# A change to a kernel

A Trainium2 kernel in raw Bass. Each change is traced through the code before it is run; then its result is given, and at the end why.

## The inputs

From the reference program:

~~~python
kernel_name = 'mk_adj_resnorm_d2_adj_r2_f76ee5'
~~~

The reference program's inputs, by name, type and shape:

~~~text
x: float32 [16, 512, 128]
adj: float32 [16, 512, 512]
nodemask: float32 [16, 512]
L0_gnn_weight: float32 [5, 128, 128]
L0_gnn_w_ih: float32 [384, 128]
L0_gnn_w_hh: float32 [384, 128]
L0_gnn_b_ih: float32 [384]
L0_gnn_b_hh: float32 [384]
L1_gnn_W1: float32 [5, 128, 256]
L1_gnn_b1: float32 [5, 256]
L1_gnn_W2: float32 [5, 256, 128]
L1_gnn_b2: float32 [5, 128]
L1_gnn_fusion_w: float32 [5]
~~~

## The kernel

This version passes the check below. Parts that the changes do not touch are left out, as marked.

~~~python
from contextlib import ExitStack
from math import e as EULER
import concourse.bass as bass
from concourse import mybir
ALU = mybir.AluOpType
ACT = mybir.ActivationFunctionType
AX_X = mybir.AxisListType.X
F32 = mybir.dt.float32
F16 = mybir.dt.float16
F8 = mybir.dt.float8e4
U32 = mybir.dt.uint32
P = 128
B, N, D = 16, 512, 128
L = 5
NI = N // P
K = B * L
GROUPS = [list(range(25)), [0, 1, 2, 3, 4, 5, 6, 7, 8], [0, 9, 10, 11, 12, 13, 14],
          [6, 7, 8, 12, 13, 14], [3, 4, 5, 9, 10, 11]]
G = len(GROUPS)
HID = 256
NH = HID // P
Q = 4
S = P // Q
NC = B // Q
EPS = 1e-5
WARM_UP = 6
WSCALE = 1024.0
# ... lines 28 to 44 left out
LAYER = [GRAPH[:t].count(g) for t, g in enumerate(GRAPH)]
# ... lines 46 to 63 left out
TAIL = NC - 1
SLOT = [Q * sum(len(m) for m in GROUPS[1:g]) for g in range(1, G + 1)]
# ... lines 66 to 71 left out
BATCH_EA = {n: i + 1 for i, n in enumerate(("selt", "A01", "A2", "B0a", "B0b", "B1a", "B1b", "Sa", "Sb",
                                            "Ta", "Tb", "Db"))}
BATCH_GP = {n: i + 1 for i, n in enumerate(("zero", "sel", "ge", "le", "br", "bda", "row"))}
EARLY = K - 2
assert E0 == Q * TAIL
COLS_OF = [slice(S if t >= K - Q else 0, N) for t in range(K)]
# ... lines 78 to 83 stand in the diff
    for name, at in BATCH_AT.items():
        if at == (k, half):
            return name
# ... lines 87 to 95 left out
def graph_net_kernel(nc, x, adj, nodemask, weight, w_ih, w_hh, b_ih, b_hh, W1, b1, W2, b2, fusion_w, out):
    ctx = ExitStack()
    with ctx:
        def sb(name, shape, dt):
            return ctx.enter_context(nc.sbuf_tensor(name, shape, dt))
        def pb(name, shape):
            return ctx.enter_context(nc.psum_tensor(name, shape, F32))
        def sem(name):
            return ctx.enter_context(nc.semaphore(name))
# ... lines 105 to 111 left out
        AG = sb("AG", [P, 2, 2, N], F16)
        Y = sb("Y", [P, 4, NI, D], F32)
# ... lines 114 to 118 left out
        WC = sb("WC", [P, L, 2, 3, D], F16)
# ... lines 120 to 122 left out
        IDF = sb("IDF", [P, P], F32)
        I32 = sb("I32", [P, S], F32)
        rows_m, rows_i, rows_h, rows_1 = 0, B * NI, B * NI + 3, B * NI + 6
        ROWS = sb("ROWS", [rows_1 + G * NH, P], F32)
# ... lines 127 to 134 left out
        MV = sb("MV", [P, 4 + NC, NI, 2], F32)
        VE = sb("VE", [P, 4 + NC, NI + 1], F32)
        RS = sb("RS", [P, 4 + NC, NI + 1], F32)
# ... lines 138 to 143 stand in the diff
        CMT = sb("CMT", [P, G, S], F32)
        FW = sb("FW", [P, G], F32)
        FX = sb("FX", [P, G], F32)
        EC = sb("EC", [P, G], F32)
        FS = sb("FS", [P, 4], F32)
        MS = sb("MS", [P, G], F32)
        DEG = sb("DEG", [P, 3, G * NC], F32)
# ... lines 151 to 157 stand in the diff
        ZO = sb("ZO", [P, D], F32)
        scr = BD[:, :, :, :, :].rearrange("p g c q s -> p (g c q s)")
        WI = scr[:, 0:3 * D].rearrange("p (g e) -> p g e", g=3)
# ... lines 161 to 175 left out
        pZ = pb("pZ", [P, N])
# ... lines 177 to 189 left out
        AGE = as_flat[:, 7 * D:8 * D].bitcast(F16).rearrange("p (h q n) -> p h q n", h=2, q=Q)
# ... lines 191 to 203 left out
        GM = as_part(848, PACK)
        BR = as_part(976, PACK)
# ... lines 206 to 210 left out
        LAST_BANKS = [pA2[:, 1, :], pC, pA2[:, 0, :], pC, pA2[:, 1, :], pR, pZ]
        LAST_PARTS = [slice(0, 3), slice(3, G)]
# ... lines 213 to 225 left out
        ld_g = sem("ld_g")
        st_y = [sem(f"st_y{i}") for i in range(4)]
        st_z = sem("st_z")
# ... lines 229 to 249 left out
        b2_v = sem("b2_v")
        chain = sem("chain")
        deg_v = sem("deg_v")
        BD_STEPS = 4 + Q
        bd_p = sem("bd_p")
# ... lines 255 to 266 left out
        z_mm = sem("z_mm")
        in_mm = sem("in_mm")
        sig_r = sem("sig_r")
        sig_z = sem("sig_z")
# ... lines 271 to 281 left out
        f_ym = sem("f_ym")
        f_y = sem("f_y")
        f_st = sem("f_st")
# ... lines 285 to 290 stand in the diff
        f_on = sem("f_on")
        f_dn = sem("f_dn")
        f_dv = sem("f_dv")
        c_mm = sem("c_mm")
        c_ea = sem("c_ea")
# ... lines 296 to 303 left out
        z_v = sem("z_v")
        z_p = sem("z_p")
        z_o = sem("z_o")
# ... lines 307 to 325 left out
        def _(sp):
            def load_x(b):
                if b >= 3:
                    sp.wait_ge(nat_lo, b - 2)
                    sp.wait_ge(x_t, b - 2)
                sp.dma_start(XS[:, b % 3, :, :], x[b, :, :].rearrange("(i p) d -> p i d", p=P)).then_inc(ld_x[b % 3], 16)
            def load_a(b):
                sp.dma_start(AS[:, b % 3, :, :], adj[b, :, :].rearrange("(i p) n -> p i n", p=P)).then_inc(ld_a[b % 3], 16)
            def transpose(t):
                b = GRAPH[t]
                if LAYER[t] == 0:
                    sp.wait_ge(nat_lo, b + 1)
# ... lines 338 to 340 left out
                else:
                    sp.wait_ge(ag_mm, t - 1)
                    if LAYER[t - 2] == 0 and t >= 4:
                        sp.wait_ge(turn[t % 2], 16 * ((t - 2) // 2))
                    sp.wait_ge(h_lo, KEPT[PREV[t]])
# ... lines 346 to 348 left out
            def turn_back(b):
                sp.wait_ge(h_lo, KEPT[FINAL[b]])
                if b < 4:
                    sp.wait_ge(bd_p, BD_STEPS - 1)
                else:
                    sp.wait_ge(st_y[b % 4], 32 * (b // 4))
# ... lines 355 to 366 stand in the diff
                sp.wait_ge(g_zo, 1)
                sp.dma_start(out[Q * c:Q * c + Q, 0:S, :], FUB[:, c, :]).then_inc(st_z, 16)
            sp.dma_start(WHS, w_hh.rearrange("(g c) d -> c g d", c=P)).then_inc(ld_wh, 16)
            sp.dma_start(WI, w_ih.rearrange("(g c) d -> c g d", c=P)).then_inc(ld_wi, 16)
            sp.dma_start(WL[:, 0, :], weight[0, :, :]).then_inc(ld_wi, 16)
            for i in range(NI):
                sp.dma_start(AS[:, 0, i, :], adj[0, i * P:(i + 1) * P, :]).then_inc(ld_a0[i], 16)
            sp.wait_ge(ld_wi, 32)
# ... lines 375 to 379 left out
            sp.dma_start(WL[:, 1:L, :], weight[1:L, :, :].rearrange("l d e -> d l e")).then_inc(ld_wl, 16)
# ... lines 381 to 387 left out
                        store_y(b)
            for b in range(B - 4):
                if FINAL[b] + SCALED[b] + 5 >= K:
# ... lines 391 to 397 stand in the diff
            sp.wait_ge(st_z, 16 * NC)
        @block.gpsimd
        def _(pool):
            g_ = nc.gpsimd
            g_.memset(IDF[:, :], 0.0).then_inc(ident, 1)
            pool.wait_ge(ident, 1)
            g_.affine_select(out=IDF[:, :], in_=IDF[:, :], compare_op=ALU.not_equal, fill=1.0,
                             base=0, pattern=[[-1, P]], channel_multiplier=1).then_inc(ident, 1)
# ... lines 406 to 411 stand in the diff
                for run in runs_of(members):
                    last = g_.memset(CM[:, g, run[0]:run[-1] + 1], 1.0)
            last.then_inc(masks0, 1)
# ... lines 415 to 419 left out
            def first_state(t):
# ... lines 421 to 426 left out
                g_.tensor_tensor(H[:, b, :], HT[:, b, 0, :], HT[:, b, 1, :], ALU.add).then_inc(hm, 1)
            def kept_share(k):
# ... lines 429 to 433 left out
                pool.wait_ge(sig_z, k + 1)
                cs = COLS_OF[k]
                g_.tensor_tensor(ZH[:, cs], Z[:, cs], H[:, b, cs], ALU.mult).then_inc(zh_p, 1)
            def halves(b):
# ... lines 438 to 440 left out
                g_.tensor_tensor(YM[:, :, :], y_halves(b)[:, 0], y_halves(b)[:, 1], ALU.add).then_inc(f_sum, 1)
# ... lines 442 to 445 left out
            def residual(b):
                pool.wait_ge(f_ym, b + 1)
                if b >= 4:
                    pool.wait_ge(st_y[b % 4], 32 * (b // 4))
                pool.wait_ge(ld_xr[b % 3], 16 * (b // 3 + 1))
                g_.tensor_tensor(Y[:, b % 4, :, :], YM[:, :, :], XR[:, b % 3, :, :], ALU.add).then_inc(f_y, 1)
            def inverse_root(b):
                w = b % 4
                if b >= 4:
                    pool.wait_ge(f_on, b - 3)
                if b < E0:
                    pool.wait_ge(f_mv, b + 1)
                    g_.tensor_scalar(VE[:, w, 0:NI], MV[:, w, :, 1], 1.0 + EPS, EPS * EPS, ALU.mult, ALU.add)
                    g_.tensor_scalar(VE[:, w, NI:NI + 1], MV[:, w, 0:1, 1], EPS, None, ALU.add).then_inc(f_sc, 1)
                    pool.wait_ge(f_sc, 3 * b + 1)
                    g_.tensor_tensor(RS[:, w, :], VE[:, w, :], NHALF[:, 0:NI + 1], ALU.pow).then_inc(f_sc, 1)
                    pool.wait_ge(f_sc, 3 * b + 2)
                    g_.tensor_tensor(VE[:, w, 0:NI], MV[:, w, :, 0], RS[:, w, 0:NI], ALU.mult)
                    g_.tensor_tensor(VE[:, w, NI:NI + 1], MV[:, w, 0:1, 0], RS[:, w, NI:NI + 1], ALU.mult).then_inc(f_sc, 1)
                    pool.wait_ge(f_sc, 3 * b + 3)
                    g_.tensor_scalar(NB[:, w, :], VE[:, w, :], -1.0, None, ALU.mult).then_inc(f_nb, 1)
# ... lines 467 to 475 stand in the diff
            def prepare_batch(k):
                at = [sum(len(m) for m in GROUPS[1:g]) for g in range(1, G + 1)]
                if k == 55:
# ... lines 479 to 496 left out
                elif 59 <= k < 61:
# ... lines 498 to 503 left out
                    if g == G - 1:
                        last.then_inc(g_gp, 1)
                        pool.wait_ge(g_gp, BATCH_GP["bda"])
                        rows = BD[:, 0, 0:TAIL, :, 0:len(GROUPS[0])].rearrange("p c q n -> p (c q) n")
                        g_.tensor_scalar(rows, rows, IDF[:, BIAS_ROW:BIAS_ROW + 1], None, ALU.add).then_inc(g_gp, 1)
                elif k == 57:
                    for g in range(1, G):
                        part = GM[:, SLOT[g - 1]:SLOT[g]]
# ... lines 512 to 515 left out
                    for g in range(1, G):
                        part = GM[:, SLOT[g - 1]:SLOT[g]]
# ... lines 518 to 520 left out
                    for g in range(1, G):
                        part = BR[:, SLOT[g - 1]:SLOT[g]]
# ... lines 523 to 526 left out
            def early_messages(k):
# ... lines 528 to 531 left out
                g_.tensor_copy(AGE[:, :, GRAPH[k] - E0, :], AG[:, k % 2, :, 0:S]).then_inc(e_ag, 1)
            def early_share():
                pool.wait_ge(e_z, 1)
                g_.tensor_tensor(ZHE.rearrange("p (q n) -> p q n", q=Q), ZE.rearrange("p (q n) -> p q n", q=Q),
                                 HP, ALU.mult).then_inc(e_zh, 1)
            def early_root():
                pool.wait_ge(e_var, 3)
# ... lines 539 to 545 stand in the diff
                last.then_inc(f_dn, 1)
            links = [0]
            def link(ins):
                links[0] += 1
                ins.then_inc(bd_p, 1)
                pool.wait_ge(bd_p, links[0])
            def prepare(k):
                if k == 6:
                    pool.wait_ge(fw_x, 1)
                    g_.tensor_tensor(FW[:, :], EC[:, :], FX[:, :], ALU.pow).then_inc(fw_p, 1)
# ... lines 556 to 559 left out
                elif 8 <= k < 8 + G:
                    g = k - 8
                    if g == 0:
                        pool.wait_ge(ld_c, 16 * Q)
# ... lines 564 to 567 left out
                elif k == 13:
                    pool.wait_ge(cols_v, 2)
                    ins = g_.tensor_tensor(AMF, AMF, I32[:, None, :].to_broadcast([P, G * NC, S]), ALU.add)
# ... lines 571 to 584 left out
                elif 19 <= k < 19 + Q:
                    rows = slice(S * (k - 19), S * (k - 19) + S)
# ... lines 587 to 604 left out
            for k in range(2, K):
# ... lines 606 to 630 left out
                for b in range(B):
                    if k == FINAL[b] + TURNED[b] and b < B - 2:
                        residual(b)
                    if k == FINAL[b] + SCALED[b] - 1 and b < E0:
                        inverse_root(b)
                prepare(k)
# ... lines 637 to 647 stand in the diff
            tr = nc.tensor.transpose
            pe.wait_ge(ident, 2)
            for _ in range(WARM_UP):
                mm(pHN[:, 0:P], IDF[:, :], IDF[:, :], start=True, stop=True)
# ... lines 652 to 656 left out
            def merge(l, bank):
                mm(bank[:, 0:3 * D], WLT[:, l, :], WIT, start=True, stop=True).then_inc(wc_mm, 1)
            def aggregate(k):
# ... lines 660 to 666 left out
                for i in range(NI):
# ... lines 668 to 671 left out
                    for h in range(2):
                        last = mm(pA2[:, k % 2, :], NAT[:, k % 2, h, i, :], A8[:, b, i, :],
                                  start=(h == 0 and i == 0), stop=(h == 1 and i == NI - 1))
                last.then_inc(ag_mm, 1)
            def split_product(bank, w_hi, w_lo, v_hi, v_lo, start, stop):
# ... lines 677 to 683 stand in the diff
                if k < 2:
                    pe.wait_ge(x_hi, k + 1)
                    pe.wait_ge(x_lo, k + 1)
                elif LAYER[k] == 0:
                    pe.wait_ge(turn[k % 2], 16 * (k // 2))
# ... lines 689 to 698 stand in the diff
            def first_gates_of_state():
                hi, lo = HT[:, 0, 0, :], HT[:, 0, 1, :]
# ... lines 701 to 712 left out
                split_product(pZ[:, :], WH[:, 0, 1, :], WH[:, 1, 1, :], hi, lo, True, False)
            def gates_of_messages(k):
                l, cs = LAYER[k], COLS_OF[k]
                ag = [AG[:, k % 2, h, cs] for h in range(2)]
                wc = [[WC[:, l, h, g, :] for g in range(3)] for h in range(2)]
                if k == NEW_LAYER[l]:
# ... lines 719 to 731 stand in the diff
                for i in range(NI):
                    for h in range(2):
                        last = mm(AGC, NAT[:, (K - 1) % 2, h, i, :], A8[:, B - 1, i, 0:S],
                                  start=(h == 0 and i == 0), stop=(h == 1 and i == NI - 1))
                last.then_inc(e_ac, 1)
            def early_gates():
                ht = [HT[:, E0:E0 + Q, h, 0:S] for h in range(2)]
                ag = [AGE[:, h, :, :] for h in range(2)]
                wh = [[WH[:, h, g, :] for g in range(3)] for h in range(2)]
                wc = [[WC[:, L - 1, h, g, :] for g in range(3)] for h in range(2)]
# ... lines 742 to 746 left out
                pe.wait_ge(e_ag, Q - 1)
# ... lines 748 to 752 left out
                product(banks[2], wc, 1, ag, False, True).then_inc(e_mm, 1)
                product(banks[3], wc, 2, ag, True, True).then_inc(e_mm, 1)
            def early_back():
                pe.wait_ge(e_h, 2)
                tr(pA2[:, 0, 0:P], HE, IDF[:, :]).then_inc(e_tr, 1)
            def back(b):
                pe.wait_ge(h_v, FINAL[b] + 1)
                if b == BY_DMA:
                    pe.wait_ge(g_dv, 1)
                if b == E0:
                    pe.wait_ge(g_fu, 2)
                if b == B - 1:
                    pe.wait_ge(t_v, K)
                elif b > BY_DMA:
                    pe.wait_ge(f_ym, b)
                for i in range(NI):
                    last = tr(BACK_BANKS[b][:, i * P:(i + 1) * P], H[:, b, i * P:(i + 1) * P], IDF[:, :])
                last.then_inc(f_mm, 1)
            def conv_a(c, bank):
                pe.wait_ge(ag_lo, K)
                pe.wait_ge(e_x, 1)
# ... lines 774 to 808 stand in the diff
                if stage == "prep":
                    pe.wait_ge(g_gp, BATCH_GP["bda"])
                    pe.wait_ge(ld_g, 64)
                    tr(pC[:, 0:P], SEL, IDF[:, :])
                    tr(pC[:, P:P + G], ROWS[0:G, :], IDF[0:G, 0:G]).then_inc(g_mm, 1)
                    mm(short, SEL, BDA[:, :, P:WIDE], start=True, stop=True).then_inc(g_mm, 1)
                elif stage == "A01":
                    pe.wait_ge(f_x1, 2 * Q)
# ... lines 817 to 821 left out
                elif stage == "A2":
                    pe.wait_ge(f_x1, TAIL * Q)
                    pe.wait_ge(g_ea, BATCH_EA["A01"])
                    mm(pC[:, 0:WIDE], X1[:, 2, :], BDA[:, 2, :], start=True, stop=True).then_inc(g_mm, 1)
                elif stage in ("B0", "B1"):
                    h = int(stage[1])
                    pe.wait_ge(g_ea, BATCH_EA["B0a" if h else "A2"])
                    mm(wide[0], W1S[:, 0, h * P:(h + 1) * P], YTB[:, :, 0:P], start=True, stop=True).then_inc(g_mm, 1)
                    if h == 0:
                        pe.wait_ge(f_ym, E0)
# ... lines 832 to 869 left out
            def between(k):
                if k == 2:
                    pe.wait_ge(ld_wl, 16)
                    pe.wait_ge(cols_v, 1)
                    for l in range(1, L):
                        last = tr(pC[:, (l - 1) * D:l * D], WL[:, l, :], IDF[:, :])
                    last.then_inc(wl_t, 1)
                if 3 <= k < L + 2:
                    l = k - 2
                    if l == 1:
                        pe.wait_ge(wl_v, 1)
                    else:
                        pe.wait_ge(wc_lo, l - 1)
                    merge(l, pF if l % 2 else pC)
            def first_messages():
                pe.wait_ge(ld_r, 16 * 4)
                rows = ROWS.shape[0]
# ... lines 887 to 898 left out
            tr(pIN[:, 3 * D:4 * D], WL[:, 0, :], IDF[:, :]).then_inc(wi_t, 1)
# ... lines 900 to 903 left out
            for k in range(1, K):
# ... lines 905 to 916 left out
                between(k)
                if at := batch_stage(k, 1):
                    batch(at)
                if k == EARLY - 1:
                    early_aggregate()
                    back(E0)
# ... lines 923 to 952 stand in the diff
            conv_sum(range(3, G), FUT)
        @block.scalar
        def _(act):
            fn = nc.scalar.activation
# ... lines 957 to 961 left out
            def load_weights(k):
                if k == 3:
                    act.dma_start(FW[:, :], fusion_w.partition_broadcast(P)).then_inc(ld_f, 16)
                if 4 <= k < 4 + Q:
                    q = k - 4
# ... lines 967 to 973 stand in the diff
                    act.dma_start(W1S[:, :, :], W1.rearrange("g d e -> d g e")).then_inc(ld_g, 16)
                if k == 18:
                    act.dma_start(W2S[:, :, :, :], W2.rearrange("g (j h) e -> h g j e", j=NH)).then_inc(ld_g, 16)
                if k == EARLY - 12:
                    act.wait_ge(a_cast, 2 * (B - 1))
                    act.dma_start(XE, x[E0:E0 + Q, 0:S, :]).then_inc(ld_e, 16)
# ... lines 980 to 989 left out
            def natural_hi(t):
# ... lines 991 to 996 left out
                fn(NAT[:, t % 2, 0, :, :], XS[:, b % 3, :, :], ACT.Copy).then_inc(nat_hi, 1)
# ... lines 998 to 1000 left out
            def merged_hi(l, bank):
                act.wait_ge(wc_mm, l + 1)
                fn(WC[:, l, 0, :, :].rearrange("p g d -> p (g d)"), bank[:, 0:3 * D], ACT.Copy,
                   scale=WSCALE).then_inc(wc_hi, 1)
# ... lines 1005 to 1012 left out
            def reset_gate(k):
# ... lines 1014 to 1016 left out
                cs = COLS_OF[k]
                fn(R[:, cs], pR[:, cs], ACT.Sigmoid, bias=BRZ[:, 0:1], scale=UNSCALE).then_inc(sig_r, 1)
            def update_gate(k):
                act.wait_ge(z_mm, k + 1)
# ... lines 1021 to 1023 left out
                cs = COLS_OF[k]
                fn(Z[:, cs], pZ[:, cs], ACT.Sigmoid, bias=BRZ[:, 1:2], scale=UNSCALE).then_inc(sig_z, 1)
            def new_gate(k):
                act.wait_ge(u_v, k + 1)
                cs = COLS_OF[k]
                fn(pIN[:, cs], T[:, cs], ACT.Tanh, bias=BI[:, 2:3], scale=UNSCALE).then_inc(n_a, 1)
# ... lines 1030 to 1035 left out
            def early_hi():
                act.wait_ge(e_ac, 1)
                fn(AGE[:, 0, Q - 1, :], AGC, ACT.Copy).then_inc(e_hi, 1)
            def early_gate(out, bank, bias, done):
                act.wait_ge(e_mm, 1)
                fn(out, bank, ACT.Sigmoid, bias=bias, scale=UNSCALE).then_inc(done, 1)
            def early_new():
                act.wait_ge(e_t, 2)
# ... lines 1044 to 1050 stand in the diff
                       bias=NB[0:S, w, NI:NI + 1], scale=RS[0:S, w, NI:NI + 1]).then_inc(f_x1, 1)
                    blocks = list(blocks)[1:] + [0]
                for i in blocks:
                    if b < E0 and i == 0:
                        act.wait_ge(f_x1, b + 1)
                    last = fn(Y[:, w, i, :], Y[:, w, i, :], ACT.Identity,
                              bias=NB[:, w, i:i + 1], scale=RS[:, w, i:i + 1])
                last.then_inc(f_on, 1)
            def read_a(c, bank):
                act.wait_ge(c_mm, 1)
                fn(YT[:, :], bank[:, 0:COL[G]], ACT.Copy).then_inc(c_ea, 1)
            def read_b(part, bank):
                act.wait_ge(c_mm, 2 + part)
                act.wait_ge(zero_p, 1)
                groups = LAST_PARTS[part]
                n = COL[groups.stop] - COL[groups.start]
                for g in range(groups.start, groups.stop):
                    for h in range(NH):
                        at = h * n + COL[g] - COL[groups.start]
                        last = fn(H1[:, h, g, :].rearrange("p (q n) -> p q n", n=S)[:, :, 0:ROWS_OF[g]],
# ... lines 1071 to 1076 stand in the diff
                if stage == "prep":
                    act.wait_ge(g_mm, BATCH_MM["selt"])
                    fn(SELT, pC[:, 0:P], ACT.Copy).then_inc(g_ea, 1)
                elif stage == "A01":
                    act.wait_ge(g_mm, BATCH_MM["A01"])
                    fn(YTB[:, 0:2, :].rearrange("p c x -> p (c x)"), pC[:, 0:2 * WIDE], ACT.Copy).then_inc(g_ea, 1)
                elif stage == "A2":
                    act.wait_ge(g_mm, BATCH_MM["A2"])
                    fn(YTB[:, 2, :], pC[:, 0:WIDE], ACT.Copy).then_inc(g_ea, 1)
                elif stage in ("B0", "B1"):
# ... lines 1087 to 1089 left out
                    fn(H1B[:, h, :, 0:P], wide[0], ACT.Relu, bias=B1[:, 0, h:h + 1]).then_inc(g_ea, 1)
# ... lines 1091 to 1094 left out
                elif stage == "S":
# ... lines 1096 to 1098 left out
                    fn(STB[:, :, 0:P].rearrange("p c (q n) -> p c q n", q=Q)[:, :, :, 0:n],
                       wide[0].rearrange("p c (q n) -> p c q n", q=Q)[:, :, :, 0:n], ACT.Copy).then_inc(g_ea, 1)
# ... lines 1101 to 1120 left out
            fn(WH[:, 0, :, :].rearrange("p g d -> p (g d)"), pA2[:, 1, 0:3 * D], ACT.Copy,
               scale=WSCALE).then_inc(wh_hi, 1)
# ... lines 1123 to 1135 left out
            for k in range(1, K):
# ... lines 1137 to 1161 left out
                if k == EARLY + 1:
                    read_a(TAIL, LAST_BANKS[0])
                    read_b(0, LAST_BANKS[1])
                reset_gate(k)
                update_gate(k)
                if k == 1:
# ... lines 1168 to 1173 stand in the diff
                if k == EARLY - 1:
                    early_gate(RE, pRE, BRZ[:, 0:1], e_r)
# ... lines 1176 to 1195 stand in the diff
        def _(dve):
            v = nc.vector
            links = [0]
            def link(ins):
                links[0] += 1
                ins.then_inc(chain, 1)
                dve.wait_ge(chain, links[0])
# ... lines 1203 to 1224 left out
            def candidate(k):
                cs = COLS_OF[k]
# ... lines 1227 to 1232 left out
            def new_state(k):
                cs = COLS_OF[k]
# ... lines 1235 to 1257 left out
            def early_stats():
# ... lines 1259 to 1267 left out
                v.tensor_scalar(VE[:, 4 + TAIL, 1:2], MV[:, 4 + TAIL, 1:2, 1], EPS, None, ALU.add).then_inc(e_var, 1)
            def early_x():
                dve.wait_ge(e_rs, 1)
                v.tensor_scalar(X1[:, TAIL, :], YE, MV[:, 4 + TAIL, 1, 0:1], RS[:, 4 + TAIL, 1:2],
                                ALU.subtract, ALU.mult).then_inc(e_x, 1)
            def masked(b):
# ... lines 1274 to 1280 left out
                v.tensor_tensor(YM[:, :, :], src, MASK[:, b, :].unsqueeze(2).to_broadcast([P, NI, D]), ALU.mult).then_inc(f_ym, 1)
            def stats_of_rows(b):
                dve.wait_ge(f_y, b + 1)
                for i in range(NI):
                    last = v.bn_stats(ST[:, i, :], Y[:, b % 4, i, :])
                last.then_inc(f_st, 1)
            def variances(b):
                w = b % 4
                dve.wait_ge(f_st, b + 1)
                if b >= 4:
                    dve.wait_ge(f_nb, b - 3)
# ... lines 1292 to 1301 stand in the diff
                stats_of_rows(b)
                variances(b)
            def scales(b):
                w = b % 4
# ... lines 1306 to 1313 stand in the diff
                last.then_inc(f_dv, 1)
            def masked_residual(b):
                dve.wait_ge(f_mm, b - BY_DMA + 1)
                dve.wait_ge(st_y[b % 4], 32 * (b // 4))
# ... lines 1318 to 1323 left out
            def softmax_shift():
                dve.wait_ge(ld_f, 16)
                link(v.tensor_reduce(FS[:, 1:2], FW[:, :], AX_X, ALU.max))
                v.tensor_scalar(FX[:, :], FW[:, :], FS[:, 1:2], None, ALU.subtract).then_inc(fw_x, 1)
# ... lines 1328 to 1332 left out
            def sum_degrees():
# ... lines 1334 to 1337 left out
                link(v.tensor_scalar(DG[1], DG[2], -1.0, 1.0, ALU.mult, ALU.add))
                link(v.transpose(CMT[:, :, :].bitcast(U32).rearrange("p g s -> p (g s)"),
                                 CM[:, :, :].bitcast(U32).rearrange("p g s -> p (g s)")))
                v.tensor_tensor(DG[2].rearrange("p (g c) -> p g c", g=G), DG[1].rearrange("p (g c) -> p g c", g=G),
                                CMT[:, :, 0:1].to_broadcast([P, G, NC]), ALU.mult).then_inc(deg_v, 1)
            def transpose_adjacency():
# ... lines 1344 to 1356 stand in the diff
                    v.tensor_copy(WLT[:, 1:L, :].rearrange("p l d -> p (l d)"), pC[:, :]).then_inc(wl_v, 1)
                if 3 <= k < L + 2:
                    merged_lo(k - 2, pF if (k - 2) % 2 else pC)
                if k == 3:
                    for q in range(Q):
                        v.tensor_copy(ONE[S * q:S * q + S, 1:2], MASK[0:S, E0 + q, 0:1])
# ... lines 1363 to 1367 left out
                elif k == 8:
                    softmax_scale()
                elif k == 14:
                    sum_degrees()
                elif k == 17:
# ... lines 1373 to 1378 stand in the diff
                dve.wait_ge(g_gp, BATCH_GP["br"])
                blocks = BDD[:, :, 0:PACK]
                v.tensor_tensor(blocks, pF[:, 0:TAIL * PACK].rearrange("p (c x) -> p c x", c=TAIL),
                                GM[:, None, :].to_broadcast([P, TAIL, PACK]), ALU.mult)
                v.tensor_scalar(STB[:, :, BIAS_ROW], pC[:, P:P + 1].to_broadcast([P, TAIL]), FW[:, 0:1], None, ALU.mult)
                link(v.tensor_tensor(STB[:, :, WIDE:WIDE + G - 1],
                                     pC[:, None, P + 1:P + G].to_broadcast([P, TAIL, G - 1]),
                                     FW[:, None, 1:G].to_broadcast([P, TAIL, G - 1]), ALU.mult))
                v.tensor_tensor(blocks, blocks, BR[:, None, :].to_broadcast([P, TAIL, PACK]), ALU.add).then_inc(g_dv, 1)
            def batch_first():
                dve.wait_ge(g_mm, BATCH_MM["Da"])
                v.scalar_tensor_tensor(out=FUB[:, :, :], in0=wide[0], scalar=0.0, in1=X1[:, 0:TAIL, :],
                                       op0=ALU.max, op1=ALU.add).then_inc(g_fu, 1)
            def batch_sum():
                dve.wait_ge(g_mm, BATCH_MM["sum"])
                dve.wait_ge(g_fu, 1)
                v.tensor_tensor(FUB[:, :, :], wide[1], FUB[:, :, :], ALU.add).then_inc(g_fu, 1)
# ... lines 1396 to 1404 left out
                v.tensor_scalar(VE[:, 4:4 + TAIL, 0], MV[:, 4:4 + TAIL, 0, 1], EPS, None, ALU.add).then_inc(g_z, 1)
            def batch_normalise():
                dve.wait_ge(g_rs, 1)
                for c in range(TAIL):
                    last = v.tensor_scalar(FUB[:, c, :], FUB[:, c, :], MV[:, 4 + c, 0, 0:1], RS[:, 4 + c, 0:1],
                                           ALU.subtract, ALU.mult)
                last.then_inc(g_zo, 1)
            def stats_z():
                dve.wait_ge(c_mm, 8)
# ... lines 1414 to 1423 stand in the diff
            dve.wait_ge(wh_hi, 1)
            split_lo(WH[:, 0, :, :], WH[:, 1, :, :], pA2[:, 1, :]).then_inc(wh_lo, 1)
# ... lines 1426 to 1433 left out
            v.tensor_scalar(BHN[:, :], BH[:, 2:3], WSCALE, None, ALU.mult).then_inc(cols_v, 1)
# ... lines 1435 to 1440 left out
            for k in range(1, K):
# ... lines 1442 to 1481 left out
                for b in range(B):
                    if k == FINAL[b] + TURNED[b] and b < E0:
                        masked(b)
                    if k == FINAL[b] + TURNED[b] + 1 and b < E0:
                        if b < BY_DMA:
                            stats_of_rows(b)
                        else:
                            stats(b)
                if k == EARLY - 1:
                    early_candidate()
                if k == EARLY:
# ... lines 1493 to 1508 stand in the diff
def kernel(**inputs):
    import numpy as _np
    import concourse.bacc as _bacc
# ... lines 1512 to 1522 left out
~~~

## The check

Each version is built for the chip and then run in the instruction-level simulator with its race detector on. The run must end, and the outputs must be finite and agree with the reference within bounds. A version can fail by a data race, a semaphore race, a deadlock, NaN or inf, wrong values, a read of memory that it has not written, or a refusal by the build. The simulator fills memory that was never written with NaN and refuses most reads of bytes that still belong to an earlier tile.

## Change 1, to the kernel above

~~~diff
--- before.py
+++ after.py
@@ -78,6 +78,7 @@
 ROWS_OF = [S if max(m) >= S // 2 else S // 2 for m in GROUPS]
 BIAS_ROW = len(GROUPS[0])
 assert BIAS_ROW < S
+LAST_BIAS_ROW = P - S + BIAS_ROW
 assert ROWS_OF == [S] + [S // 2] * (G - 1)
 COL = [sum(Q * r for r in ROWS_OF[:g]) for g in range(G + 1)]
 def batch_stage(k, half):
@@ -138,6 +139,8 @@
         NB = sb("NB", [P, 4, NI + 1], F32)
         NHALF = sb("NHALF", [P, G * NC], F32)
         ONE = sb("ONE", [P, 2], F32)
+        EPSC = sb("EPSC", [P, 2], F32)
+        SD = sb("SD", [P, 2, NI + 1], F32)
         BD = sb("BD", [P, G, NC, Q, S], F32)
         X1 = sb("X1", [P, NC, D], F32)
         CM = sb("CM", [P, G, S], F32)
@@ -151,7 +154,7 @@
         DG = [DEG[:, i, :] for i in range(3)]
         W1S = sb("W1S", [P, G, HID], F32)
         W2S = sb("W2S", [P, G, NH, D], F32)
-        B2S = sb("B2S", [P, G, D], F32)
+        BDT = sb("BDT", [P, G, Q, S], F32)
         YT = sb("YT", [P, COL[G]], F32)
         H1 = sb("H1", [P, NH, G, P], F32)
         S2 = sb("S2", [P, G, D], F32)
@@ -285,6 +288,7 @@
         f_mv = sem("f_mv")
         f_var = sem("f_var")
         f_rs = sem("f_rs")
+        f_sd = sem("f_sd")
         f_nb = sem("f_nb")
         f_sc = sem("f_sc")
         f_x1 = sem("f_x1")
@@ -355,12 +359,16 @@
                 sp.dma_start_transpose(y_halves(b).rearrange("p h i d -> p (h i) d"),
                                        HT[:, b, :, :].rearrange("p h n -> p (h n)")).then_inc(back_t[b % 2], 16)
             def store_y(b):
-                sp.wait_ge(f_on, b + 1)
-                if E0 <= b < B - 2:
+                if E0 <= b < B - 1:
                     sp.wait_ge(f_dn, b - E0 + 1)
                 if b >= B - 2:
-                    sp.wait_ge(f_dv, b - B + 3)
-                sp.dma_start(out[b, S:P, :], Y[S:P, b % 4, 0, :]).then_inc(st_y[b % 4], 16)
+                    sp.wait_ge(f_dv, B - b)
+                if b == B - 1:
+                    sp.dma_start(out[b, S:P, :], Y[S:P, b % 4, 0, :]).then_inc(st_y[b % 4], 16)
+                if b != B - 2:
+                    sp.wait_ge(f_on, b + 1 if b < B - 2 else b)
+                if b < B - 1:
+                    sp.dma_start(out[b, S:P, :], Y[S:P, b % 4, 0, :]).then_inc(st_y[b % 4], 16)
                 sp.dma_start(out[b, P:N, :].rearrange("(i p) d -> p i d", p=P),
                              Y[:, b % 4, 1:NI, :]).then_inc(st_y[b % 4], 16)
             def store_z(c):
@@ -391,7 +399,7 @@
                     store_y(b)
             for c in range(TAIL):
                 store_z(c)
-            for b in range(B - 4, B):
+            for b in (B - 4, B - 3, B - 1, B - 2):
                 store_y(b)
             for slot in range(4):
                 sp.wait_ge(st_y[slot], 32 * (B // 4))
@@ -406,6 +414,8 @@
             g_.memset(ONE[:, :], 1.0).then_inc(consts, 1)
             g_.memset(EC[:, :], EULER)
             g_.memset(NHALF[:, :], -0.5)
+            g_.memset(EPSC[:, 0:1], EPS * EPS)
+            g_.memset(EPSC[:, 1:2], EPS)
             g_.memset(CM[:, :, :], 0.0).then_inc(masks0, 1)
             pool.wait_ge(masks0, 1)
             for g, members in enumerate(GROUPS):
@@ -467,9 +477,6 @@
                     return
                 pool.wait_ge(f_var, b - E0 + 1)
                 g_.tensor_tensor(RS[:, w, 0:NI], VE[:, w, 0:NI], NHALF[:, 0:NI], ALU.pow).then_inc(f_rs, 1)
-            def inverse_root_z():
-                pool.wait_ge(z_v, 3)
-                g_.tensor_tensor(RS[:, 4 + TAIL, 0:1], VE[:, 4 + TAIL, 0:1], NHALF[:, 0:1], ALU.pow).then_inc(z_p, 1)
             def inverse_roots_batch():
                 pool.wait_ge(g_z, 3)
                 g_.tensor_tensor(RS[:, 4:4 + TAIL, 0], VE[:, 4:4 + TAIL, 0], NHALF[:, 0:TAIL], ALU.pow).then_inc(g_rs, 1)
@@ -539,7 +546,6 @@
                 g_.tensor_tensor(RS[:, 4 + TAIL, 1:2], VE[:, 4 + TAIL, 1:2], NHALF[:, 0:1], ALU.pow).then_inc(e_rs, 1)
             def normalise(b, blocks):
                 w = b % 4
-                pool.wait_ge(f_nb, b + 1)
                 for i in blocks:
                     last = g_.tensor_scalar(Y[:, w, i, :], Y[:, w, i, :], MV[:, w, i, 0:1], RS[:, w, i:i + 1],
                                             ALU.subtract, ALU.mult)
@@ -637,11 +643,11 @@
                 prepare_batch(k)
             assert links[0] == BD_STEPS - 1
             residual(B - 2)
+            pool.wait_ge(f_nb, E0 + 2)
             normalise(E0, range(2))
-            inverse_root(B - 2)
-            normalise(E0 + 1, range(2, NI))
-            inverse_root(B - 1)
-            inverse_root_z()
+            normalise(E0 + 1, range(2))
+            pool.wait_ge(f_rs, 3)
+            normalise(B - 2, range(2))
         @block.tensor
         def _(pe):
             mm = nc.tensor.matmul
@@ -677,7 +683,7 @@
                 mm(bank, w_hi, v_hi, start=start, stop=False)
                 mm(bank, w_hi, v_lo, start=False, stop=False)
                 return mm(bank, w_lo, v_hi, start=False, stop=stop)
-            def gates_of_state(k, between=lambda: None):
+            def gates_of_state(k):
                 b = GRAPH[k]
                 cs = COLS_OF[k]
                 ht = [HT[:, b, h, cs] for h in range(2)]
@@ -689,10 +695,11 @@
                 if k > 0:
                     pe.wait_ge(t_v, k)
                 split_product(pHN[:, cs], WH[:, 0, 2, :], WH[:, 1, 2, :], ht[0], ht[1], True, True)
+                if k == K - 1:
+                    conv_b(0, LAST_BANKS[1])
                 if k > 0:
                     pe.wait_ge(sig_r, k)
                 split_product(pR[:, cs], WH[:, 0, 0, :], WH[:, 1, 0, :], ht[0], ht[1], True, False)
-                between()
                 if k > 0:
                     pe.wait_ge(sig_z, k)
                 split_product(pZ[:, cs], WH[:, 0, 1, :], WH[:, 1, 1, :], ht[0], ht[1], True, False)
@@ -719,13 +726,10 @@
                     pe.wait_ge(wc_lo, l + 1)
                 pe.wait_ge(ag_lo, k + 1)
                 split_product(pR[:, cs], wc[0][0], wc[1][0], ag[0], ag[1], False, True).then_inc(r_mm, 1)
-                if k < K - 1:
-                    split_product(pZ[:, cs], wc[0][1], wc[1][1], ag[0], ag[1], False, True).then_inc(z_mm, 1)
+                split_product(pZ[:, cs], wc[0][1], wc[1][1], ag[0], ag[1], False, True).then_inc(z_mm, 1)
                 if k > 0:
                     pe.wait_ge(h_v, k)
                 split_product(pIN[:, cs], wc[0][2], wc[1][2], ag[0], ag[1], True, True).then_inc(in_mm, 1)
-                if k == K - 1:
-                    split_product(pZ[:, cs], wc[0][1], wc[1][1], ag[0], ag[1], False, True).then_inc(z_mm, 1)
             def early_aggregate():
                 pe.wait_ge(turn[(K - 1) % 2], 16 * ((K - 1) // 2))
                 pe.wait_ge(g_fu, 2)
@@ -774,35 +778,33 @@
                 mm(bank[:, 0:COL[1]], X1[:, c, :], BD[:, 0, c, :, :], start=True, stop=True)
                 mm(bank[:, COL[1]:COL[G]].rearrange("p (g q n) -> p g q n", g=G - 1, q=Q), X1[:, c, :],
                    BD[:, 1:G, c, :, 0:S // 2], start=True, stop=True).then_inc(c_mm, 1)
-            def conv_b(groups, bank):
+            def conv_b(part, bank):
+                groups = LAST_PARTS[part]
                 n = COL[groups.stop] - COL[groups.start]
+                if part == 0:
+                    pe.wait_ge(c_ea, 1)
                 for g in range(groups.start, groups.stop):
                     for h in range(NH):
                         at = h * n + COL[g] - COL[groups.start]
                         last = mm(bank[:, at:at + COL[g + 1] - COL[g]], W1S[:, g, h * P:(h + 1) * P],
                                   YT[:, COL[g]:COL[g + 1]], start=True, stop=True)
                 last.then_inc(c_mm, 1)
-            def conv_s(groups, bank, behind_first=lambda: None):
+            def conv_s(groups, bank):
                 for j, g in enumerate(groups):
                     for h in range(NH):
                         last = mm(bank[:, j * P:(j + 1) * P], H1[:, h, g, :], W2S[:, g, h, :],
                                   start=(h == 0), stop=(h == NH - 1))
-                    if j == 0:
-                        behind_first()
                 last.then_inc(c_mm, 1)
-            def conv_d(c, groups, bank, biased=False):
+            def conv_d(groups, bank):
                 for j, g in enumerate(groups):
-                    last = mm(bank[:, j * P:(j + 1) * P], BD[:, g, c, :, :].rearrange("p q n -> p (q n)"), S2[:, g, :],
-                              start=not biased, stop=not biased or j == len(groups) - 1)
+                    last = mm(bank[:, j * P:(j + 1) * P], BDT[:, g, :, :].rearrange("p q n -> p (q n)"), S2[:, g, :],
+                              start=True, stop=True)
                 last.then_inc(c_mm, 1)
             def conv_sum(groups, bank):
                 for g in groups:
                     last = mm(bank, IDF[:, :], H1[:, 0, g, :], start=False, stop=(g == G - 1))
                 if g == G - 1:
                     last.then_inc(c_mm, 1)
-            def biases(groups, bank):
-                pe.wait_ge(b2_v, 1)
-                mm(bank, IDF[:, :], B2S[:, groups, :].rearrange("p g e -> p (g e)"), start=True, stop=False)
             wide = [t[:, 0:TAIL * P].rearrange("p (c x) -> p c x", c=TAIL) for t in (pC, pF)]
             short = pF[:, 0:TAIL * PACK].rearrange("p (c x) -> p c x", c=TAIL)
             def batch(stage):
@@ -923,30 +925,25 @@
                 if k == EARLY:
                     early_back()
                     back(E0 + 1)
-                if k == EARLY + 1:
-                    pe.wait_ge(c_ea, 1)
-                    conv_b(LAST_PARTS[0], LAST_BANKS[1])
-                    gates_of_messages(k)
-                else:
-                    gates_of_messages(k)
+                gates_of_messages(k)
                 if k <= 2:
                     aggregate(k + 1)
-            back(E0 + 2)
-            conv_b(LAST_PARTS[1], LAST_BANKS[2])
-            pe.wait_ge(sig_r, K)
-            biases(LAST_PARTS[0], LAST_BANKS[5][:, 0:3 * D])
-            pe.wait_ge(sig_z, K)
-            biases(LAST_PARTS[1], LAST_BANKS[6][:, 0:2 * D])
+            back(B - 2)
+            conv_b(1, LAST_BANKS[2])
             pe.wait_ge(f_ym, B - 1)
             mm(FUT, IDF[:, :], X1[:, TAIL, :], start=True, stop=False)
             pe.wait_ge(c_ea, 2)
-            conv_s(range(0, 3), LAST_BANKS[3], lambda: back(B - 1))
+            conv_s(range(0, 3), LAST_BANKS[3])
+            back(B - 1)
             pe.wait_ge(c_ea, 3)
             conv_s(range(3, G), LAST_BANKS[4])
+            pe.wait_ge(b2_v, 2)
+            pe.wait_ge(sig_r, K)
             pe.wait_ge(c_ea, 4)
-            conv_d(TAIL, range(0, 3), LAST_BANKS[5], True)
+            conv_d(range(0, 3), LAST_BANKS[5])
+            pe.wait_ge(sig_z, K)
             pe.wait_ge(c_ea, 5)
-            conv_d(TAIL, range(3, G), LAST_BANKS[6], True)
+            conv_d(range(3, G), LAST_BANKS[6])
             pe.wait_ge(c_ea, 6)
             conv_sum(range(0, 3), FUT)
             pe.wait_ge(c_ea, 7)
@@ -967,7 +964,7 @@
                     act.dma_start(AB[S * q:S * q + S, :, :],
                                   adj.rearrange("(c q) n m -> q n c m", q=Q)[q, 0:S, :, 0:S]).then_inc(ld_c, 16)
                 if k == 13:
-                    act.dma_start(B2S[:, :, :], b2.partition_broadcast(P)).then_inc(ld_g, 16)
+                    act.dma_start(S2[P - S:P, :, :], b2.partition_broadcast(S)).then_inc(ld_g, 16)
                     act.wait_ge(cols_t, 1)
                     act.dma_start(ROWS[0:G, :], b2).then_inc(ld_g, 16)
                 if k == 14:
@@ -1044,7 +1041,7 @@
                 fn(pINE, TE, ACT.Tanh, bias=BI[:, 2:3], scale=UNSCALE).then_inc(e_n, 1)
             def normalise(b, blocks=range(NI)):
                 w = b % 4
-                act.wait_ge(f_nb, b + 1)
+                act.wait_ge(f_nb, b + 1 if b < B - 2 else b)
                 if b < E0:
                     n = b % Q
                     fn(X1[S * n:S * n + S, b // Q, :], Y[0:S, w, 0, :], ACT.Identity,
@@ -1071,6 +1068,12 @@
                                   bank[:, at:at + COL[g + 1] - COL[g]].rearrange("p (q n) -> p q n", q=Q), ACT.Relu,
                                   bias=B1[:, g, h:h + 1])
                 last.then_inc(c_ea, 1)
+            def deviation(b):
+                act.wait_ge(f_mv, b + 1)
+                fn(SD[:, b % 2, 0:NI], MV[:, b % 4, :, 1], ACT.Sqrt, bias=EPSC[:, 0:1], scale=1.0 + EPS).then_inc(f_sd, 1)
+            def deviation_z():
+                act.wait_ge(z_v, 2)
+                fn(SD[:, 0, NI:NI + 1], MV[:, 4 + TAIL, 0:1, 1], ACT.Sqrt, bias=EPSC[:, 1:2], scale=1.0).then_inc(z_p, 1)
             wide = [t[:, 0:TAIL * P].rearrange("p (c x) -> p c x", c=TAIL) for t in (pC, pF)]
             short = pF[:, 0:TAIL * PACK].rearrange("p (c x) -> p c x", c=TAIL)
             def batch(stage):
@@ -1168,6 +1171,8 @@
                     natural_hi(3)
                 if EARLY - 1 <= k <= EARLY:
                     masked(E0 + k - EARLY + 1)
+                if k == EARLY + 1:
+                    normalise(E0, range(2, NI))
                 new_gate(k)
                 if k <= 2:
                     aggregated_hi(k + 1)
@@ -1176,20 +1181,29 @@
                     early_gate(ZE, pZE, BRZ[:, 1:2], e_z)
                     early_new()
             read_b(1, LAST_BANKS[2])
-            normalise(E0, range(2, NI))
-            normalise(E0 + 1, range(2))
-            for part, groups in enumerate(LAST_PARTS):
+            fn(FS[:, 3:4], ONE[:, 0:1], ACT.Sqrt)
+            def read_s(part):
                 act.wait_ge(c_mm, 4 + part)
+                groups = LAST_PARTS[part]
                 n = (groups.stop - groups.start) * D
-                fn(S2[:, groups, :].rearrange("p g e -> p (g e)"), LAST_BANKS[3 + part][:, 0:n],
-                   ACT.Copy).then_inc(c_ea, 1)
-            for part, groups in enumerate(LAST_PARTS):
+                fn(S2[0:LAST_BIAS_ROW, groups, :].rearrange("p g e -> p (g e)"),
+                   LAST_BANKS[3 + part][0:LAST_BIAS_ROW, 0:n], ACT.Copy).then_inc(c_ea, 1)
+            def read_d(part):
                 act.wait_ge(c_mm, 6 + part)
+                groups = LAST_PARTS[part]
                 n = (groups.stop - groups.start) * D
                 fn(H1[:, 0, groups, :].rearrange("p g e -> p (g e)"), LAST_BANKS[5 + part][:, 0:n],
                    ACT.Relu).then_inc(c_ea, 1)
-            normalise(B - 2, range(2))
+            act.wait_ge(b2_v, 1)
+            read_s(0)
+            normalise(E0 + 1, range(2, NI))
+            deviation(B - 2)
+            read_s(1)
+            read_d(0)
+            read_d(1)
+            deviation(B - 1)
             normalise(B - 1, range(2, NI))
+            deviation_z()
             act.wait_ge(z_o, 1)
             act.dma_start(out[E0:B, 0:S, :], ZO[:, :]).then_inc(st_z, 16)
         @block.vector
@@ -1292,10 +1306,10 @@
                 for i in range(NI):
                     last = v.bn_aggr(MV[:, w, i, :], ST[:, i, :])
                 last.then_inc(f_mv, 1)
-                if b < E0:
-                    return
-                dve.wait_ge(f_mv, b + 1)
-                v.tensor_scalar(VE[:, w, 0:NI], MV[:, w, :, 1], 1.0 + EPS, EPS * EPS, ALU.mult, ALU.add).then_inc(f_var, 1)
+                if E0 <= b < B - 2:
+                    dve.wait_ge(f_mv, b + 1)
+                    v.tensor_scalar(VE[:, w, 0:NI], MV[:, w, :, 1], 1.0 + EPS, EPS * EPS, ALU.mult, ALU.add)\
+                        .then_inc(f_var, 1)
             def stats(b):
                 if b > 0:
                     dve.wait_ge(f_mv, b)
@@ -1306,8 +1320,13 @@
                 dve.wait_ge(f_rs, b - E0 + 1)
                 v.scalar_tensor_tensor(out=NB[:, w, 0:NI], in0=MV[:, w, :, 0], scalar=-1.0, in1=RS[:, w, 0:NI],
                                        op0=ALU.mult, op1=ALU.mult).then_inc(f_nb, 1)
+            def inverse(b):
+                dve.wait_ge(f_sd, b - B + 3)
+                dve.wait_ge(f_on, b - 3)
+                v.reciprocal(RS[:, b % 4, 0:NI], SD[:, b % 2, 0:NI]).then_inc(f_rs, 1)
             def normalise(b, blocks):
                 w = b % 4
+                dve.wait_ge(f_rs, b - E0 + 1)
                 for i in blocks:
                     last = v.tensor_scalar(Y[:, w, i, :], Y[:, w, i, :], MV[:, w, i, 0:1], RS[:, w, i:i + 1],
                                            ALU.subtract, ALU.mult)
@@ -1344,13 +1363,21 @@
                 dve.wait_ge(am_p, 2)
                 v.transpose(AT.rearrange("p g c m -> p (g c m)").bitcast(U32),
                             AM.rearrange("p g c m -> p (g c m)").bitcast(U32)).then_inc(deg_v, 1)
-                link(v.tensor_tensor(MS[:, :], FW[:, :], CMT[:, :, 0], ALU.mult))
+                link(v.tensor_scalar(MS[:, :], FW[:, :], IDF[:, LAST_BIAS_ROW:LAST_BIAS_ROW + 1], None, ALU.mult))
             def scale_biases():
                 dve.wait_ge(ld_g, 64)
                 for g in range(G):
-                    last = v.tensor_scalar(B2S[:, g, :], B2S[:, g, :], MS[:, g:g + 1], None, ALU.mult)
+                    rows = S2[P - S:P, g, :]
+                    last = v.tensor_scalar(rows, rows, MS[P - S:P, g:g + 1], None, ALU.mult)
                 last.then_inc(b2_v, 1)
                 dve.wait_ge(b2_v, 1)
+            def last_matrices():
+                dve.wait_ge(bd_p, BD_STEPS - 1)
+                for g in range(G):
+                    last = v.scalar_tensor_tensor(out=BDT[:, g, :, :], in0=CM[:, g:g + 1, :].to_broadcast([P, Q, S]),
+                                                  scalar=IDF[:, LAST_BIAS_ROW:LAST_BIAS_ROW + 1],
+                                                  in1=BD[:, g, TAIL, :, :], op0=ALU.mult, op1=ALU.add)
+                last.then_inc(b2_v, 1)
             def prepare(k):
                 if k == 2:
                     dve.wait_ge(wl_t, 1)
@@ -1373,6 +1400,8 @@
                     transpose_adjacency()
                 elif k == 18:
                     scale_biases()
+                elif k == 40:
+                    last_matrices()
             wide = [t[:, 0:TAIL * P].rearrange("p (c x) -> p c x", c=TAIL) for t in (pC, pF)]
             def batch_matrices():
                 dve.wait_ge(g_mm, BATCH_MM["bdd"])
@@ -1414,10 +1443,10 @@
                 v.bn_stats(ZST[:, :], FUT).then_inc(z_v, 1)
                 dve.wait_ge(z_v, 1)
                 v.bn_aggr(MV[:, 4 + TAIL, 0, :], ZST[:, :]).then_inc(z_v, 1)
-                dve.wait_ge(z_v, 2)
-                v.tensor_scalar(VE[:, 4 + TAIL, 0:1], MV[:, 4 + TAIL, 0:1, 1], EPS, None, ALU.add).then_inc(z_v, 1)
             def normalise_z():
                 dve.wait_ge(z_p, 1)
+                v.reciprocal(RS[:, 4 + TAIL, 0:1], SD[:, 0, NI:NI + 1]).then_inc(z_v, 1)
+                dve.wait_ge(z_v, 3)
                 v.tensor_scalar(ZO[:, :], FUT, MV[:, 4 + TAIL, 0, 0:1], RS[:, 4 + TAIL, 0:1],
                                 ALU.subtract, ALU.mult).then_inc(z_o, 1)
             transposed_lo(0, pF)
@@ -1493,16 +1522,19 @@
                     variances(E0)
                 prepare(k)
             masked(B - 2)
-            scales(B - 3)
+            scales(E0 + 1)
             new_state(K - 1)
             stats(B - 2)
             masked_residual(B - 1)
-            stats(B - 1)
-            scales(B - 2)
-            normalise(B - 2, range(2, NI))
-            stats_z()
+            dve.wait_ge(f_mv, B - 1)
+            stats_of_rows(B - 1)
+            inverse(B - 2)
+            variances(B - 1)
+            inverse(B - 1)
             scales(B - 1)
             normalise(B - 1, range(2))
+            stats_z()
+            normalise(B - 2, range(2, NI))
             normalise_z()
 _INS = ['x', 'adj', 'nodemask', 'L0_gnn_weight', 'L0_gnn_w_ih', 'L0_gnn_w_hh', 'L0_gnn_b_ih', 'L0_gnn_b_hh',
         'L1_gnn_W1', 'L1_gnn_b1', 'L1_gnn_W2', 'L1_gnn_b2', 'L1_gnn_fusion_w']
~~~

### Trace

1. Hunks in order.
   - New constant `LAST_BIAS_ROW` = 128-32+25 = 121.
   - New `EPSC`, `SD`; `B2S` becomes `BDT`; new semaphore `f_sd`.
   - `store_y` waits and order change for Y slots 2 and 3.
   - Pool: memsets of `EPSC`; `inverse_root_z` and two tail `inverse_root` calls go; new tail waits and `normalise` calls.
   - PE: `conv_b(0)` moves into `gates_of_state(K-1)`; z before in at K-1; `conv_d` reads `BDT`; `biases` goes.
   - ACT: b2 is loaded into `S2[96:128]`; `deviation`, `deviation_z`, `read_s`, `read_d`; tail reordered.
   - DVE: `inverse`, one-hot `MS`, `last_matrices`, new tail.

2. Numbers: B=16, Q=4, TAIL=3, E0=12, K=80, EARLY=78, NI=4. `B2S` held 5*128*4 = 2560 bytes and `BDT` holds 5*4*32*4 = 2560. `EPSC` and `SD` add 8 and 40 bytes. Growth is tiny.

3. Does every counted wait of the stores meet the right writers? ACT normalises 12 (in k=79), 13, then 15, after twelve earlier ones, so `f_on` reaches 13, 14, 15. Pool gives `f_dn` 1, 2, 3 for 12, 13, 14. DVE gives `f_dv` 1 for 15 and 2 for 14.
   - b=12: `f_dn`>=1, `f_on`>=13.
   - b=13: `f_dn`>=2, `f_on`>=14.
   - b=15: `f_dv`>=B-b=1, block 0 stored, then `f_on`>=15, blocks 1 to 3 stored. Blocks 0,1 are DVE, 2,3 ACT.
   - b=14: `f_dn`>=3, `f_dv`>=2; blocks 0,1 Pool, 2,3 DVE.

   Each image issues two DMAs, so the final 32*4 per slot holds. The stores match their writers.

4. `f_nb`: twelve from Pool, then `scales` of 12, 13, 15 make 13, 14, 15. ACT waits `b + 1 if b < B - 2 else b`, which gives 13, 14, 15. Pool waits 14 before 12 and 13; `scales(13)` itself waits `f_rs`>=2, so RS of both is there. Those counts agree.

5. `f_rs` now has two incrementers. Could wait 3 be met by a different mix? Pool contributes 1 and 2 (images 12, 13). DVE's `inverse(14)` follows `scales(13)`, which waited for `f_rs`>=2, so 3 and 4 can only be DVE's. Pool `f_rs`>=3 before `normalise(14)` is therefore RS slot 2. No ambiguity.

6. RS and SD hazards. `inverse(b)` waits `f_on`>=b-3: 11 and 12, so ACT's reads of RS for 10 and 11 are over. NB slot 3 is rewritten by `scales(15)` later than that wait. SD rows are 0 for 14 and 1 for 15; `deviation_z` writes SD[:,0,4], a different element. DVE reads SD after `f_sd`>=1 and >=2, both raised only by ACT. SD is written before each read.

7. DVE same-engine hazards: the Trainium skill's VectorE page says the DRAIN after every DVE op does not make a same-engine read-after-write safe. `stats_of_rows(15)` reuses ST after `f_mv`>=15; `variances(15)` waits `f_st`>=16; `scales(15)` and `normalise(15)` wait `f_rs`>=4, which follows `f_sd` 2, which follows `f_mv` 16. `normalise_z` waits `z_v`>=3 after its reciprocal. All fenced.

8. Tail deadlock? ACT: read_b(1), read_s(0) (c_mm 4), normalise 13, deviation 14 (`f_mv` 15), read_s(1), read_d(0), read_d(1), deviation 15 (`f_mv` 16), normalise 15 (`f_nb` 15), deviation_z (`z_v` 2). DVE: stats 14, masked_residual 15 (needs back(15)), inverse 14, variances 15, inverse 15, scales 15, normalise 15, stats_z (c_mm 8), normalise 14, normalise_z. PE: back(14), conv_b(1), `f_ym`>=15, conv_s(0), back(15), conv_s(1), conv_d. back(15) needs only new_state(79), earlier on DVE. `c_mm` 8 needs c_ea 7, which ACT raises before deviation 15. No cycle appears.

9. ACT `normalise(E0)` sits before `new_gate(79)`. Its `f_nb` 13 comes from `scales(E0)`, which the printed DVE tail does not contain, so it sits in the loop ahead of `new_state(79)`; it does not depend on `new_gate(79)`.

10. `conv_b(0)` inside `gates_of_state(79)` waits `c_ea`>=1, raised by ACT's `read_a` ahead of `reset_gate(79)`. That needs `conv_a`, whose call is in left-out PE lines, so its place relative to `gates_of_state(79)` is not visible. Formerly the same wait stood before `r_mm` of step 79, and the state products moved behind it carry no increments, so nothing else depends on the move. The removed `between` parameter had a default; no printed caller passes it. It writes pC while pR is not yet started, and pHN is closed: separate banks.

11. Bias arithmetic. `MS` = FW * IDF[:,121], so only row 121 is non-zero. S2[96:128] holds b2; scaling leaves FW*b2 on row 121 and zeros on the others. `read_s` writes rows 0 to 120 only, after `b2_v`>=1. `BDT` row 121 gains CM[g,n], which Pool's memset put on all partitions, so member columns receive FW*b2 and others nothing; the former `MS` masked output rows by CMT to the same effect. Row 121 of BD itself is q=3, n=25, which no group contains. The values agree.

12. Are the operands legal? S2[96:128] and MS[96:128] start in one quadrant; `S2[0:121]` starts at 0. `BDT` inputs all start at partition 0. `ld_g`>=64 covers the four loads, as before. PE reads BDT and S2 row 121 after `b2_v`>=2.

13. `last_matrices` waits `bd_p`>=7 while BD_STEPS is 8. Pool's assert counts 7 links; the eighth increment is in left-out lines. `last_matrices` runs at k=40, long after the printed BD stage at k=19..22. The later Pool edit of BD touches only `0:TAIL`, not TAIL.

14. conv_d banks: pR after `sig_r`>=80, pZ after `sig_z`>=80, one matmul per column range with start and stop, so the Trainium skill's zero-region rule (bits cleared, not data) does no harm. pC for conv_s(0) follows c_ea 2; pA2[:,1] follows c_ea 3.

15. Square root: sqrt(var*(1+EPS)+EPS²) then reciprocal equals the former power, and sqrt(var+EPS) for z. EPSC is written at Pool's start, ahead of `masks0` on the same strict FIFO, and ACT is ordered behind Pool's later increments, at the latest through `b2_v`. The dummy Sqrt writes FS column 3 from ONE column 0, both written. The skill's loose sqrt budget is far better as measured.

16. Nothing printed fails. The riskiest new access is the shared S2 rows 96..127, closed by `act.wait_ge(b2_v, 1)` and `pe.wait_ge(b2_v, 2)`. What remains is the unseen `conv_a` position and the eighth `bd_p` step. A pass is expected.

Verdict before the run: it passes the check (chance of passing: 77 in 100).

### Result

The version passed the check.

## Why change 1 passed

A near version failed with a data race:

~~~text
RaceCondition: Single-core race (core 0)
READ(Y) without proper synchronization with prior op WRITE(Y) which is Activation instruction #591, but this READ is only synchronized with Activation instructions through #590. The current op is SDMA packets on HWDGE queue of Activation (qActDynamicHW) engines 0,1,2,3,4,5,6,7,8,9,10,11,12,13,14,15 (#56 on engine 0).
Prior Instruction I-5579 : ACT Activation wait:S[f_nb]>=15 out=[dt.float32@Y_set+1792:[[2048, 128], [1, 128]]] in=[dt.float32@Y_set+1792:[[2048, 128], [1, 128]], dt.float32@NB_set+17:[[20, 128], [1, 1]], dt.float32@RS_set+17:[[40, 128], [1, 1]], 0] func=ActivationFunctionType.Identity 
[cut]
~~~

From that version to this one:

~~~diff
--- before.py
+++ after.py
@@ -360,14 +360,16 @@
                                        HT[:, b, :, :].rearrange("p h n -> p (h n)")).then_inc(back_t[b % 2], 16)
             def store_y(b):
-                if b < B - 2:
-                    sp.wait_ge(f_on, b + 1)
                 if E0 <= b < B - 1:
                     sp.wait_ge(f_dn, b - E0 + 1)
                 if b >= B - 2:
                     sp.wait_ge(f_dv, B - b)
-                sp.dma_start(out[b, S:P, :], Y[S:P, b % 4, 0, :]).then_inc(st_y[b % 4], 16)
-                n = 2 if b == B - 1 else NI
-                sp.dma_start(out[b, P:n * P, :].rearrange("(i p) d -> p i d", p=P),
-                             Y[:, b % 4, 1:n, :]).then_inc(st_y[b % 4], 16)
+                if b == B - 1:
+                    sp.dma_start(out[b, S:P, :], Y[S:P, b % 4, 0, :]).then_inc(st_y[b % 4], 16)
+                if b != B - 2:
+                    sp.wait_ge(f_on, b + 1 if b < B - 2 else b)
+                if b < B - 1:
+                    sp.dma_start(out[b, S:P, :], Y[S:P, b % 4, 0, :]).then_inc(st_y[b % 4], 16)
+                sp.dma_start(out[b, P:N, :].rearrange("(i p) d -> p i d", p=P),
+                             Y[:, b % 4, 1:NI, :]).then_inc(st_y[b % 4], 16)
             def store_z(c):
                 sp.wait_ge(g_zo, 1)
@@ -400,9 +402,7 @@
             for b in (B - 4, B - 3, B - 1, B - 2):
                 store_y(b)
-            sp.wait_ge(z_o, 1)
-            sp.dma_start(out[E0:B, 0:S, :], ZO[:, :]).then_inc(st_z, 16)
             for slot in range(4):
                 sp.wait_ge(st_y[slot], 32 * (B // 4))
-            sp.wait_ge(st_z, 16 * (NC + 1))
+            sp.wait_ge(st_z, 16 * NC)
         @block.gpsimd
         def _(pool):
@@ -1204,7 +1204,7 @@
             deviation(B - 1)
             normalise(B - 1, range(2, NI))
-            act.dma_start(out[B - 1, 2 * P:N, :].rearrange("(i p) d -> p i d", p=P), Y[:, (B - 1) % 4, 2:NI, :])\
-                .then_inc(st_z, 16)
             deviation_z()
+            act.wait_ge(z_o, 1)
+            act.dma_start(out[E0:B, 0:S, :], ZO[:, :]).then_inc(st_z, 16)
         @block.vector
         def _(dve):
~~~

The access that the message concerns is the store of image 15's blocks 2 and 3. ACT writes them in `normalise(B - 1, range(2, NI))`, and that call raises `f_on` only on its last instruction. SP stores them behind `sp.wait_ge(f_on, b + 1 if b < B - 2 else b)`, which is 15 for image 15. ACT's normalise runs 12 times, then for images 12, 13 and 15, so 15 is reached exactly when those blocks are written. `sp.wait_ge(f_dv, B - b)`, 1 here, covers DVE's blocks 0 and 1.

The near version instead issued `act.dma_start(out[B - 1, 2 * P:N, :]...` directly after that normalise, with no wait. The message blames a write at `Y_set+1792`: 3*512 + 2*128, slot 3, block 2. The write is Activation #591, while the DMA was ordered only through #590. The rule is in the message, and the Trainium skill's PSUM page agrees: the sequencer waits for earlier instructions to be dispatched, not completed. Issuing from the writer's own queue therefore does not order the DMA behind the write. The DMA left on ACT here, from `ZO`, follows `act.wait_ge(z_o, 1)`, and SP's `st_z` total is three `store_z` plus this one, 16*4.

On a chip. No chip run of this version is shown, and a pass in the simulator leaves that open.

The trace in hindsight. The forecast was right. Step 3 decided it, with "`f_on`>=15, blocks 1 to 3 stored"; step 16 nevertheless named the S2 rows as riskiest. Step 8 is false in "back(15) needs only new_state(79)": `back` also has `pe.wait_ge(t_v, K)`, with K = 80. Step 13's "the eighth increment is in left-out lines" is a guess: the wait needs 7, and the assert shows that the 7 links supply it. Steps 9, 10 and 13 rested on left-out lines: the place of `scales(E0)`, the `conv_a` call, and when the links end. The pass settles those doubts for the simulator only.

To carry over. When a store moves between queues, check that a wait or an explicit drain covers the last instruction writing each block; being issued after the write, even on the writing engine's own queue, does not order the DMA.
